# A change to a kernel

A Trainium2 kernel in raw Bass. Each change is traced through the code before it is run; then its result is given, and at the end why.

## The inputs

From the reference program:

~~~python
kernel_name = 'mk_conv_preact_d1_conv_nchw384_6276e6'
_drawn_inputs = setup_inputs
def setup_inputs(seed: int = 0):
    np.random.seed(seed)
    _w = jnp.asarray
    def _rec_inputs():
        import jax
        import jax.numpy as jnp
        _gk = jax.random.key(seed)
        x = -0.0001476 + 0.9999 * jax.random.normal(jax.random.fold_in(_gk, 1), (32, 384, 56, 56), jnp.float32)
        return x
    x = _rec_inputs()
    def _L0_conv_setup():
        import jax, jax.numpy as jnp
        import numpy as np
        C = 384
        def dwconv(x, w, pad_h, pad_w, stride=(1, 1)):
            return jax.lax.conv_general_dilated(x, w, window_strides=stride, padding=((pad_h, pad_h), (pad_w, pad_w)), dimension_numbers=('NCHW', 'OIHW', 'NCHW'), feature_group_count=C)
        key = jax.random.key(seed)
        ks = jax.random.split(key, 12)
        f = lambda k, shape: jax.random.normal(k, shape, dtype=jnp.float32) * 0.05
        return {'x': jax.random.normal(ks[0], (32, C, 56, 56), dtype=jnp.float32), 'w77': f(ks[1], (C, 1, 7, 7)), 'b77': f(ks[2], (C,)), 'w53': f(ks[3], (C, 1, 5, 3)), 'b53': f(ks[4], (C,)), 'w35': f(ks[5], (C, 1, 3, 5)), 'b35': f(ks[6], (C,)), 'w7w': f(ks[7], (C, 1, 1, 7)), 'w7h': f(ks[8], (C, 1, 7, 1)), 'w5w': f(ks[9], (C, 1, 1, 5)), 'w5h': f(ks[10], (C, 1, 5, 1))}
    _L0_conv_all = _L0_conv_setup()
    _L0_conv_in = {k: v for k, v in _L0_conv_all.items() if k in ('w77', 'b77', 'w53', 'b53', 'w35', 'b35', 'w7w', 'w7h', 'w5w', 'w5h', )}
    del _L0_conv_all
    return {
        "x": x,
        "L0_conv_w77": _L0_conv_in["w77"],
        "L0_conv_b77": _L0_conv_in["b77"],
        "L0_conv_w53": _L0_conv_in["w53"],
        "L0_conv_b53": _L0_conv_in["b53"],
        "L0_conv_w35": _L0_conv_in["w35"],
        "L0_conv_b35": _L0_conv_in["b35"],
        "L0_conv_w7w": _L0_conv_in["w7w"],
        "L0_conv_w7h": _L0_conv_in["w7h"],
        "L0_conv_w5w": _L0_conv_in["w5w"],
        "L0_conv_w5h": _L0_conv_in["w5h"],
    }
def setup_inputs(seed=0):
    import zlib
    import numpy as np
    out = dict(_drawn_inputs(seed))
    spreads = {}
    factors = {'L0_conv_w7w': 3.654, 'L0_conv_w7h': 3.761, 'L0_conv_w5w': 4.756, 'L0_conv_w5h': 4.898}
    for name, (base, spread) in spreads.items():
        noise = np.random.default_rng([zlib.crc32(name.encode()), seed]).standard_normal(out[name].shape)
        drawn = base * np.exp(spread * noise) if base else spread * noise
        out[name] = jnp.asarray(drawn.astype(out[name].dtype))
    for name, factor in factors.items():
        out[name] = (out[name] * factor).astype(out[name].dtype)
    return out
~~~

## The kernel

This version passes the check below. Parts that the changes do not touch are left out, as marked.

~~~python
import concourse.bass as bass
from concourse import mybir
from contextlib import ExitStack
def kernel_body(nc: bass.Bass, x, w77, b77, w53, b53, w35, b35, w7w, w7h, w5w, w5h, out):
    fp32 = mybir.dt.float32
    fp16 = mybir.dt.float16
    ALU = mybir.AluOpType
    ACT = mybir.ActivationFunctionType
    AX = mybir.AxisListType
    B, C, H, W = x.shape
    P = 128
    GROUPS = 32
    CG = C // GROUPS
    Q = P // B
    ROWS = H // Q
    PIX = ROWS * W
    PAD = 3
    TAPS = 2 * PAD + 1
    IR = ROWS + 2 * PAD
# ... lines 20 to 38 stand in the diff
    PER = PIX // STAT
    NSTAT = NCH * PER
    LATE = 2
    N_EARLY = 16
    SPREAD_AT = 4
    VAR_AT = 4
# ... lines 45 to 58 stand in the diff
            return ctx.enter_context(nc.sbuf_tensor(name, shape, dt))
        def sem(name):
            return ctx.enter_context(nc.semaphore(name))
# ... lines 62 to 88 stand in the diff
        spread = sb("spread", [P, Q, 3], fp32)
        quad = sb("quad", [P, Q, 3], fp32)
        image = sb("image", [P, B], fp32)
        same = sb("same", [P, P], fp32)
        mv = sb("mv", [P, 2], fp32)
        tmp = sb("tmp", [P, 4], fp32)
        root = sb("root", [P, 1], fp32)
        warm = sb("warm", [P, 2], fp32)
        pace = sb("pace", [P, 1], fp32)
        quarter = sb("quarter", [P, Q], fp32)
# ... lines 99 to 105 stand in the diff
        weights_loaded = sem("weights_loaded")
        strip_zeroed = sem("strip_zeroed")
        ident_zeroed = sem("ident_zeroed")
# ... lines 109 to 124 stand in the diff
        same_ready = sem("same_ready")
        spread_ready = sem("spread_ready")
        quad_ready = sem("quad_ready")
        stat_step = sem("stat_step")
        var_ready = sem("var_ready")
        root_ready = sem("root_ready")
        recip_ready = sem("recip_ready")
        scale_step = sem("scale_step")
# ... lines 133 to 144 stand in the diff
                eng.wait_ge(semaphore, value)
        def last_group(g):
            return g == GROUPS - 1
        def later(g, i, d):
            g2, i2 = g + (i + d) // CG, (i + d) % CG
            return g2, i2, g2 < GROUPS
        def x_rows(q):
# ... lines 152 to 160 stand in the diff
        ZERO_PARTS = [(0, 0, CHUNK), (0, CHUNK, CG)] + [(j, 0, CG) for j in range(1, XRING)]
        def zeroed_part(e):
# ... lines 163 to 172 stand in the diff
                for q in range(Q):
                    top, rows = x_rows(q)
                    at = (top - (q * ROWS - PAD)) * W
                    src = bass.AP(x.tensor, (g * CG + k * CHUNK) * H * W + top * W,
                                  [[C * H * W, B], [H * W, CHUNK], [1, rows * W]])
                    sp.dma_start(xin[q::Q, slot, k * CHUNK:(k + 1) * CHUNK, at:at + rows * W],
                                 src).then_inc(x_loaded[slot][k], 16)
            def store(g, slot, k):
                for q in range(Q):
                    dst = bass.AP(out.tensor, (g * CG + k * CHUNK) * H * W + q * PIX,
                                  [[C * H * W, B], [H * W, CHUNK], [1, PIX]])
                    sp.dma_start(dst, xin[q::Q, slot, k * CHUNK:(k + 1) * CHUNK, HALO:HALO + PIX]).then_inc(x_stored[k], 16)
            for e in range(AHEAD):
                part = zeroed_part(e)
                sp.wait_ge(above_zeroed, part)
                sp.wait_ge(below_zeroed, part)
                load(e // NCH, e // NCH, e % NCH)
            def steps(g):
                for k in range(NCH):
# ... lines 192 to 197 stand in the diff
                    g2, k2 = g + ahead // NCH, ahead % NCH
                    if g2 < GROUPS:
# ... lines 200 to 205 stand in the diff
                sp.wait_ge(x_stored[k], GROUPS * (16 * Q))
        @block.gpsimd
        def _(pool):
            for part, (j, i0, i1) in enumerate(ZERO_PARTS):
                nc.gpsimd.memset(xin[:, j, i0:i1, 0:HALO], 0.0).then_inc(above_zeroed, 1)
                if part == 0:
                    nc.gpsimd.memset(ident[:, :], 0.0).then_inc(ident_zeroed, 1)
# ... lines 213 to 232 stand in the diff
                nc.gpsimd.tensor_tensor(u, r0, r0, ALU.mult).then_inc(scale_step, 1)
                nc.gpsimd.tensor_tensor(nrm[:, 2:4], outside[:, :], mv[:, 0:1].to_broadcast([P, 2]),
                                        ALU.mult).then_inc(scale_step, 1)
                pool.wait_ge(scale_step, step + 2)
                nc.gpsimd.tensor_tensor(u, u, ve, ALU.mult).then_inc(scale_step, 1)
                pool.wait_ge(scale_step, step + 3)
                nc.gpsimd.tensor_scalar(u, u, -0.5 * XSCALE, 1.5 * XSCALE, ALU.mult, ALU.add).then_inc(scale_step, 1)
                pool.wait_ge(scale_step, step + 4)
                nc.gpsimd.tensor_tensor(nrm[:, 0:1], r0, u, ALU.mult).then_inc(scale_step, 1)
                pool.wait_ge(scale_step, step + 5)
                nc.gpsimd.tensor_scalar(nrm[:, 1:2], nrm[:, 0:1], mv[:, 0:1], -1.0, ALU.mult, ALU.mult).then_inc(norm_ready, 1)
            pool.wait_ge(outside_ready, 1)
            pool.wait_ge(recip_ready, 1)
            scale_and_shift(0)
# ... lines 247 to 262 stand in the diff
                late = 1 if g == 0 else 0
                for i in range(CG):
# ... lines 265 to 287 stand in the diff
        def _(act):
            def standard_deviation(g):
                act.wait_ge(var_ready, g + 1)
                nc.scalar.activation(root[:, :], tmp[:, 0:1], ACT.Sqrt).then_inc(root_ready, 1)
            def normalise(g, i):
# ... lines 293 to 337 stand in the diff
                    high(0, i - 2)
            high(0, 2)
            act.wait_ge(chan_loaded, 16)
            def steps(g):
                late = 1 if g == 0 else 0
                for i in range(CG):
                    second_half(g, i)
                    g2, i2, there = later(g, i, 4)
                    if there:
                        normalise(g2, i2)
                    g2, i2, there = later(g, i, 3)
                    if there:
                        high(g2, i2)
                    if not last_group(g):
                        if i - late == ROOT_AT:
# ... lines 353 to 356 left out
        def _(dve):
            done = [0]
            def link(ins):
                done[0] += 1
                ins.then_inc(setup_step, 1)
                dve.wait_ge(setup_step, done[0])
            for j, i0, i1 in ZERO_PARTS:
                nc.vector.memset(xin[:, j, i0:i1, HALO + PIX:SLOT], 0.0).then_inc(below_zeroed, 1)
            nc.vector.memset(warm[:, 0:1], 1.0).then_inc(warm_set, 1)
            link(nc.vector.memset(triple[:, 0:1], 1.0))
            dve.wait_ge(ident_ready, 1)
            nc.vector.tensor_reduce(image[:, :], ident[:, :].rearrange("p (b q) -> p b q", q=Q), AX.X, ALU.add)
            link(nc.vector.tensor_reduce(quarter[:, :], ident[:, :].rearrange("p (b q) -> p q b", q=Q), AX.X, ALU.add))
            nc.vector.tensor_copy(same[:, :].rearrange("p (b q) -> p b q", q=Q),
                                  image[:, :].unsqueeze(2).to_broadcast([P, B, Q])).then_inc(same_ready, 1)
            nc.vector.tensor_copy(outside[:, 0:1], quarter[:, 0:1])
            link(nc.vector.tensor_copy(outside[:, 1:2], quarter[:, Q - 1:Q]))
            nc.vector.tensor_scalar(inside[:, :], outside[:, :], -1.0, 1.0, ALU.mult, ALU.add).then_inc(outside_ready, 1)
            def statistics(g, s):
                k, part = s // PER, s % PER
                if s == 0:
                    wait(dve, triple_ready, g)
                if part == 0:
                    count = g // XRING + 1
                    dve.wait_ge(x_loaded[g % XRING][k], count * (16 * Q))
                at = HALO + part * STAT
                return nc.vector.bn_stats(bns[:, s, :], xin[:, g % XRING, k * CHUNK:(k + 1) * CHUNK, at:at + STAT])
            def aggregate(g):
# ... lines 385 to 387 left out
                dve.wait_ge(triple_ready, g + 1)
                nc.vector.tensor_tensor(spread[:, :, :], quarter[:, :].unsqueeze(2).to_broadcast([P, Q, 3]),
                                        triple[:, :].unsqueeze(1).to_broadcast([P, Q, 3]), ALU.mult).then_inc(spread_ready, 1)
            def take_quads():
                nc.vector.tensor_copy(quad[:, :, :].rearrange("p q v -> p (q v)"), qps).then_inc(stat_step, 1)
            def variance(g):
                dve.wait_ge(stat_step, g * N_STAT_STEPS + 2)
                nc.vector.memset(pace[:, :], 0.0)
                nc.vector.bn_aggr(mv[:, :], quad[:, :, :].rearrange("p q v -> p (q v)")).then_inc(stat_step, 1)
                dve.wait_ge(stat_step, g * N_STAT_STEPS + 3)
                nc.vector.tensor_scalar(ve, mv[:, 1:2], EPS, None, ALU.add).then_inc(var_ready, 1)
            def reciprocal(g):
                dve.wait_ge(root_ready, g + 1)
                nc.vector.reciprocal(r0, root[:, :]).then_inc(recip_ready, 1)
# ... lines 402 to 422 stand in the diff
            link(nc.vector.tensor_tensor(k77[:, :, 1:6, 1:6], k77[:, :, 1:6, 1:6], outer5[:, :, :, :], ALU.add))
# ... lines 424 to 442 stand in the diff
            aggregate(0)
            dve.wait_ge(quad_ready, 1)
            take_quads()
            variance(0)
# ... lines 447 to 452 stand in the diff
            def steps(g):
                first = g == 0
                late = 1 if first else 0
                more = [g + d < GROUPS for d in range(3)]
                if first:
                    pieces = [(1, s) for s in range(PER, NSTAT)] + [(2, s) for s in range(N_EARLY)]
                    a, b = NSTAT - PER, LATE + late + 1
                    upto = [a * (i + 1) // b if i < b else a + N_EARLY * max(0, i - 5) // (CG - 6) for i in range(CG)]
                else:
                    pieces = [(1, s) for s in range(N_EARLY, NSTAT)] + [(2, s) for s in range(N_EARLY)]
                    upto = [2, 4, 5, 7, 8, 9, 11, 13, 15, 17, 19, 21]
                for i in range(CG):
                    if more[1] and i - late == SPREAD_AT:
                        dve.wait_ge(half_done[0], g * CG + i + 1)
                        take_quads()
                    first_half(g, i)
                    if more[1] and i - late == VAR_AT:
                        variance(g + 1)
                    if more[1] and i - late == RECIP_AT:
                        reciprocal(g + 1)
                    for d, s in pieces[upto[i - 1] if i else 0:upto[i]]:
                        if more[d]:
                            last = statistics(g + d, s)
                    if more[1] and i - late == LATE:
                        last.then_inc(stat_step, 1)
                        aggregate(g + 1)
                    g2, i2, there = later(g, i, 2)
                    if there:
                        low(g2, i2)
            for g in range(GROUPS):
# ... lines 483 to 501 stand in the diff
                for h, (c0, c1) in enumerate(HALVES):
                    a, b = max(reach, c0), min(reach + OW, c1)
                    if a < b:
                        spans[h].append((t, a - c0, b - a, a - reach))
# ... lines 506 to 542 stand in the diff
            transpose(0, 1)
            def steps(g):
# ... lines 545 to 551 stand in the diff
_INS = ['x', 'L0_conv_w77', 'L0_conv_b77', 'L0_conv_w53', 'L0_conv_b53', 'L0_conv_w35', 'L0_conv_b35',
        'L0_conv_w7w', 'L0_conv_w7h', 'L0_conv_w5w', 'L0_conv_w5h']
def kernel(**inputs):
    import numpy as _np
    import concourse.bacc as _bacc
    from concourse import mybir as _mybir
    from concourse.bass_utils import run_bass_kernel_spmd as _run
    nc = _bacc.Bacc("TRN2", target_bir_lowering=False, num_devices=1)
    arrays, args = {}, []
    for name in _INS:
        a = _np.asarray(inputs[name])
        if a.ndim == 4 and name != 'x':
            a = a[:, :, ::-1, ::-1]
        a = _np.ascontiguousarray(a)
        arrays[f"in_{name}_dram"] = a
        args.append(nc.dram_tensor(f"in_{name}_dram", a.shape, _mybir.dt.from_np(a.dtype), kind="ExternalInput").ap())
    shape = arrays["in_x_dram"].shape
    args.append(nc.dram_tensor("out_0_dram", shape, _mybir.dt.float32, kind="ExternalOutput").ap())
# ... lines 570 to 572 left out
~~~

## The check

Each version is built for the chip and then run in the instruction-level simulator with its race detector on. The run must end, and the outputs must be finite and agree with the reference within bounds. A version can fail by a data race, a semaphore race, a deadlock, NaN or inf, wrong values, a read of memory that it has not written, or a refusal by the build. The simulator fills memory that was never written with NaN and refuses most reads of bytes that still belong to an earlier tile. The race detector takes semaphore waits and drains, with what follows from them, as order. Queue order serves between TensorE's matmuls and transposes, except in the row-tile case below; on another engine it does not order a compute instruction's write after an earlier compute instruction's read, whatever the distance. It also counts as data races, when nothing orders them, two engines on one PSUM bank and 32-partition quadrant, reads included; two matmuls from different row tiles of one tiling mode into one bank and quadrant; and two Pool instructions in which different Q7 cores both read or both write the same 16 partitions, the cores being counted from each operand's start partition. A wait on an engine's compute instruction covers its earlier compute instructions. Most reads of SBUF or PSUM bytes last written under another tensor's name are refused, padding included.

## Change 1, to the kernel above

~~~diff
--- before.py
+++ after.py
@@ -20,19 +20,30 @@
     HALO = PAD * W
     SLOT = IR * W
     TW = 6
-    NT = -(-W // TW)
+    NT = W // TW
     KP = IR * TW
     ZP = NT * KP
-    REST = W - (NT - 1) * TW
+    REST = W - NT * TW
+    RP = IR * REST
+    KR = 3 * RP
+    RW = REST + PAD
+    KB = KP + 2
+    CONST_AT = 96
+    NT_ACT = 6
     OW = TW + 2 * PAD
-    BAND = IR * OW
+    CHUNK = 4
+    NCH = CG // CHUNK
+    LINE = CHUNK * 2 * OW
+    RLINE = CHUNK * (RW + 1)
+    RECORD = IR * LINE
+    RUN = ROWS * LINE
+    RRECORD = 3 * REST * IR * RLINE
+    RRUN = ROWS * RLINE
     SPLIT = 29
     WIDE = 9
     HALVES = ((SPLIT, W), (0, SPLIT))
     BANK = 512
-    CB = C // P
-    CHUNK = 4
-    NCH = CG // CHUNK
+    NB = C // CHUNK
     XRING = 3
     AHEAD = XRING * NCH - 1
     STAT = 112
@@ -45,14 +56,17 @@
     ROOT_AT = 4
     RECIP_AT = 5
     SCALE_AT = 5
-    PAD_AT = 6
+    PAD_STEPS = {6: (0, 0), 7: (0, 1), 9: (1, 0), 10: (1, 1)}
+    PAD_STEPS_LAST = {1: (2, 0), 2: (2, 1)}
     N_STAT_STEPS = 3
     N_SCALE_STEPS = 5
     EPS = 1e-5
     XSCALE = 256.0
     KSCALE = 16384.0
-    taps_strip = nc.dram_tensor("taps_strip", [C * 2 * BAND + BAND], fp16, kind="Internal").ap()
-    chan_dram = nc.dram_tensor("chan_dram", [2, C], fp32, kind="Internal").ap()
+    taps_strip = nc.dram_tensor("taps_strip", [(NB + 1) * RECORD], fp16, kind="Internal").ap()
+    rest_strip = nc.dram_tensor("rest_strip", [(NB + 1) * RRECORD], fp16, kind="Internal").ap()
+    bias_strip = nc.dram_tensor("bias_strip", [2, NB, RUN], fp16, kind="Internal").ap()
+    chan_dram = nc.dram_tensor("chan_dram", [C], fp32, kind="Internal").ap()
     ctx = ExitStack()
     with ctx:
         def sb(name, shape, dt):
@@ -62,27 +76,35 @@
         with ExitStack() as early:
             def sb_early(name, shape, dt):
                 return early.enter_context(nc.sbuf_tensor(name, shape, dt))
-            k77 = sb_early("k77", [P, CB, TAPS, TAPS], fp32)
-            k53 = sb_early("k53", [P, CB, 5, 3], fp32)
-            k35 = sb_early("k35", [P, CB, 3, 5], fp32)
-            k7w = sb_early("k7w", [P, CB, 7], fp32)
-            k7h = sb_early("k7h", [P, CB, 7], fp32)
-            k5w = sb_early("k5w", [P, CB, 5], fp32)
-            k5h = sb_early("k5h", [P, CB, 5], fp32)
-            bia = sb_early("bia", [P, 3, CB], fp32)
-            outer7 = sb_early("outer7", [P, CB, 7, 7], fp32)
-            outer5 = sb_early("outer5", [P, CB, 5, 5], fp32)
-            kabs = sb_early("kabs", [P, CB, TAPS * TAPS], fp32)
-            kmax = sb_early("kmax", [P, CB], fp32)
-            krec = sb_early("krec", [P, CB], fp32)
-            chcol = sb_early("chcol", [P, 2, CB], fp32)
-            strip = sb_early("strip", [P, CB, 2, BAND], fp16)
-        y = sb("y", [P, 2, PIX], fp32)
+            k77 = sb_early("k77", [NB, CHUNK, TAPS, TAPS], fp32)
+            k53 = sb_early("k53", [NB, CHUNK, 5, 3], fp32)
+            k35 = sb_early("k35", [NB, CHUNK, 3, 5], fp32)
+            k7w = sb_early("k7w", [NB, CHUNK, 7], fp32)
+            k7h = sb_early("k7h", [NB, CHUNK, 7], fp32)
+            k5w = sb_early("k5w", [NB, CHUNK, 5], fp32)
+            k5h = sb_early("k5h", [NB, CHUNK, 5], fp32)
+            bia = sb_early("bia", [NB, 3, CHUNK], fp32)
+            outer7 = sb_early("outer7", [NB, CHUNK, 7, 7], fp32)
+            outer5 = sb_early("outer5", [NB, CHUNK, 5, 5], fp32)
+            kabs = sb_early("kabs", [NB, CHUNK, TAPS * TAPS], fp32)
+            kmax = sb_early("kmax", [NB, CHUNK], fp32)
+            krec = sb_early("krec", [NB, CHUNK], fp32)
+            bhi = sb_early("bhi", [NB, CHUNK], fp16)
+            blo = sb_early("blo", [NB, CHUNK], fp16)
+            chcol = sb_early("chcol", [NB, CHUNK], fp32)
+            strip = sb_early("strip", [NB, IR, CHUNK, 2, OW], fp16)
+            rstrip = sb_early("rstrip", [NB, 3, REST, IR, CHUNK, RW + 1], fp16)
+            bstrip = sb_early("bstrip", [NB, 2, ROWS, CHUNK, 2, OW], fp16)
+        y = sb("y", [P, 2, ROWS * SPLIT], fp32)
+        z = sb("z", [P, 2, ZP], fp32)
+        xL = sb("xL", [P, 3, NT * P], fp16)
         xin = sb("xin", [P, XRING, CG, SLOT], fp32)
-        z = sb("z", [P, 2, ZP], fp32)
-        xT = sb("xT", [P, 3, 2, NT * P], fp16)
-        band = sb("band", [P, CG, 2, BAND], fp16)
-        chan = sb("chan", [P, 2, C], fp32)
+        zf = sb("zf", [P, CHUNK, RP], fp32)
+        zr = sb("zr", [P, 2, CHUNK, KR], fp16)
+        xT = sb("xT", [P, 3, (NT + 1) * P], fp16)
+        band = sb("band", [P, NCH, ROWS, CHUNK, 2, OW], fp16)
+        rband = sb("rband", [P, NCH, ROWS, CHUNK, RW + 1], fp16)
+        chan = sb("chan", [P, C], fp32)
         norm = sb("norm", [P, XRING, 4], fp32)
         bns = sb("bns", [P, NSTAT, 6], fp32)
         triple = sb("triple", [P, 3], fp32)
@@ -99,7 +121,8 @@
         outside = sb("outside", [P, 2], fp32)
         inside = sb("inside", [P, 2], fp32)
         ident = sb("ident", [P, P], fp32)
-        tail = sb("tail", [1, BAND], fp16)
+        ident16 = sb("ident16", [P, P], fp16)
+        ones_at = sb("ones_at", [P, 2], fp32)
         tps = ctx.enter_context(nc.psum_tensor("tps", [P, 2, 3 * BANK], fp32))
         cps = ctx.enter_context(nc.psum_tensor("cps", [P, 2, BANK], fp32))
         qps = cps[:, 0, BANK - 3 * Q:BANK]
@@ -109,16 +132,25 @@
         ident_ready = sem("ident_ready")
         setup_step = sem("setup_step")
         strip_ready = sem("strip_ready")
+        bias_ready = sem("bias_ready")
+        bstrip_zeroed = sem("bstrip_zeroed")
+        bstrip_ready = sem("bstrip_ready")
+        rstrip_zeroed = sem("rstrip_zeroed")
+        rstrip_ready = sem("rstrip_ready")
+        const_step = sem("const_step")
+        const_ready = sem("const_ready")
+        copy_ready = sem("copy_ready")
         chcol_ready = sem("chcol_ready")
         strip_saved = sem("strip_saved")
         chan_saved = sem("chan_saved")
+        bias_saved = sem("bias_saved")
+        rest_saved = sem("rest_saved")
         chan_loaded = sem("chan_loaded")
         x_loaded = [[sem(f"x_loaded{j}_{k}") for k in range(NCH)] for j in range(XRING)]
         x_stored = [sem(f"x_stored{k}") for k in range(NCH)]
         band_loaded = [sem(f"band_loaded{k}") for k in range(NCH)]
         above_zeroed = sem("above_zeroed")
         below_zeroed = sem("below_zeroed")
-        z_zeroed = sem("z_zeroed")
         warm_set = sem("warm_set")
         outside_ready = sem("outside_ready")
         triple_ready = sem("triple_ready")
@@ -133,12 +165,15 @@
         norm_ready = sem("norm_ready")
         pad_ready = sem("pad_ready")
         z_ready = sem("z_ready")
+        z_last_ready = sem("z_last_ready")
+        rest_step = sem("rest_step")
         rest_ready = sem("rest_ready")
         transposed = sem("transposed")
         hi_ready = sem("hi_ready")
         lo_ready = sem("lo_ready")
         half_done = [sem(f"half_done{h}") for h in range(2)]
-        y_ready = [sem(f"y_ready{h}") for h in range(2)]
+        first_done = sem("first_done")
+        y_ready = sem("y_ready")
         sum_done = sem("sum_done")
         def wait(eng, semaphore, value):
             if value > 0:
@@ -152,9 +187,20 @@
             top = max(0, q * ROWS - PAD)
             return top, min(H, (q + 1) * ROWS + PAD) - top
         ve, r0, u = tmp[:, 0:1], tmp[:, 1:2], tmp[:, 2:3]
-        def y_half(n_slot, h):
+        def x_half(slot, i, h):
             c0, c1 = HALVES[h]
-            return y[:, n_slot, :].rearrange("p (r w) -> p r w", w=W)[:, :, c0:c1]
+            return xin[:, slot, i, HALO:HALO + PIX].rearrange("p (r w) -> p r w", w=W)[:, :, c0:c1]
+        def z_tiles(n, t0, t1):
+            tiles = z[:, n % 2, :]
+            return bass.AP(tiles.tensor, tiles.offset + t1 * KP - 1, [tiles.ap[0], [-KP, t1 - t0], [-TW, IR], [-1, TW]])
+        def x_tiles(slot, i, t0, t1):
+            rows = xin[:, slot, i, :].rearrange("p (r w) -> p r w", w=W)[:, :, W - t1 * TW:W - t0 * TW]
+            return rows.rearrange("p r (t c) -> p t r c", c=TW)
+        def wait_saved(eng):
+            eng.wait_ge(strip_saved, 32)
+            eng.wait_ge(chan_saved, 16)
+            eng.wait_ge(rest_saved, 32)
+            eng.wait_ge(bias_saved, 16)
         def c_half(h):
             c0, c1 = HALVES[h]
             return cps[:, h, 0:ROWS * (c1 - c0)].rearrange("p (r w) -> p r w", w=c1 - c0)
@@ -163,10 +209,17 @@
             return 1 if e == 0 else e // NCH + 2
         block = ctx.enter_context(nc.Block())
         def load_band(eng, g, k):
-            n = CHUNK * 2 * BAND
-            dst = band[0:KP, k * CHUNK:(k + 1) * CHUNK, :, :].rearrange("p c a n -> p (c a n)")
-            eng.dma_start(dst, bass.AP(taps_strip.tensor, (g * CG + k * CHUNK) * 2 * BAND,
-                                      [[OW, IR], [1, TW], [1, n]])).then_inc(band_loaded[k], 16)
+            dst = band[0:KP, k, :, :, :, :].rearrange("p r c a w -> p (r c a w)")
+            eng.dma_start(dst, bass.AP(taps_strip.tensor, (g * NCH + k) * RECORD,
+                                      [[LINE, IR], [1, TW], [1, RUN]])).then_inc(band_loaded[k], 16)
+        def load_bias(eng, g, k):
+            dst = band[KP:KB, k, :, :, :, :].rearrange("p r c a w -> p (r c a w)")
+            eng.dma_start(dst, bass.AP(bias_strip.tensor, (g * NCH + k) * RUN,
+                                      [[NB * RUN, 2], [1, RUN]])).then_inc(band_loaded[k], 16)
+        def load_rest(eng, g, k):
+            dst = rband[0:KR, k, :, :, :].rearrange("p r c w -> p (r c w)")
+            eng.dma_start(dst, bass.AP(rest_strip.tensor, (g * NCH + k) * RRECORD,
+                                      [[RLINE, KR], [1, RRUN]])).then_inc(band_loaded[k], 16)
         @block.sync
         def _(sp):
             def load(g, slot, k):
@@ -192,6 +245,7 @@
                     if not last_group(g):
                         wait(sp, half_done[1], g * CG + (k + 1) * CHUNK)
                         load_band(sp, g + 1, k)
+                    wait(sp, first_done, g * CG + (k + 1) * CHUNK)
                     wait(sp, sum_done, g * CG + (k + 1) * CHUNK)
                     store(g, g % XRING, k)
                     ahead = k + AHEAD
@@ -200,6 +254,9 @@
                         before = g if k else g - 1
                         wait(sp, x_stored[(k - 1) % NCH], (before + 1) * (16 * Q))
                         load(g2, g2 % XRING, k2)
+                    if not last_group(g):
+                        load_bias(sp, g + 1, k)
+                        load_rest(sp, g + 1, k)
             for g in range(GROUPS):
                 steps(g)
             for k in range(NCH):
@@ -213,20 +270,55 @@
                     pool.wait_ge(ident_zeroed, 1)
                     nc.gpsimd.affine_select(out=ident[:, :], in_=ident[:, :], compare_op=ALU.not_equal, fill=1.0,
                                             base=0, pattern=[[-1, P]], channel_multiplier=1).then_inc(ident_ready, 1)
-            nc.gpsimd.memset(tail[:, :], 0.0)
-            nc.gpsimd.memset(strip[:, :, :, :], 0.0).then_inc(strip_zeroed, 1)
-            nc.gpsimd.memset(z[:, :, :], 0.0).then_inc(z_zeroed, 1)
+            nc.gpsimd.memset(strip[:, :, :, :, :], 0.0).then_inc(strip_zeroed, 1)
+            nc.gpsimd.memset(rstrip[:, :, :, :, :, :], 0.0).then_inc(rstrip_zeroed, 1)
+            nc.gpsimd.memset(bstrip[:, :, :, :, :, :], 0.0).then_inc(bstrip_zeroed, 1)
+            pool.wait_ge(ident_ready, 1)
+            nc.gpsimd.tensor_copy(ident16[:, :], ident[:, :]).then_inc(copy_ready, 1)
+            nc.gpsimd.tensor_scalar(ones_at[:, 0:1], ident[:, KP:KP + 1], XSCALE, None, ALU.mult).then_inc(const_step, 1)
+            pool.wait_ge(const_step, 1)
+            nc.gpsimd.tensor_scalar(ones_at[:, 1:2], ident[:, KP + 1:KP + 2], XSCALE, ones_at[:, 0:1],
+                                    ALU.mult, ALU.add).then_inc(const_step, 1)
+            pool.wait_ge(const_step, 2)
+            nc.gpsimd.tensor_copy(xT[CONST_AT:P, :, 0:(NT - 1) * P],
+                                  ones_at[CONST_AT:P, 0:1].unsqueeze(2).to_broadcast([P - CONST_AT, 3, (NT - 1) * P]))
+            nc.gpsimd.tensor_copy(xT[CONST_AT:P, :, (NT - 1) * P:NT * P],
+                                  ones_at[CONST_AT:P, 1:2].unsqueeze(2).to_broadcast([P - CONST_AT, 3, P])).then_inc(const_ready, 1)
+            pool.wait_ge(rstrip_zeroed, 1)
+            pool.wait_ge(strip_ready, 1)
+            for part, kind in enumerate((0, 1, 0)):
+                for w in range(REST):
+                    taps = strip[:, IR - TAPS:, :, kind, OW - TAPS + PAD - w:]
+                    filled = nc.gpsimd.tensor_copy(rstrip[:, part, w, IR - TAPS:, :, 0:TAPS - PAD + w], taps)
+            filled.then_inc(rstrip_ready, 1)
             def pads(g, k, side):
                 at = (HALO + PIX) * side
                 rows = xin[:, g % XRING, k * CHUNK:(k + 1) * CHUNK, at:at + HALO]
                 nc.gpsimd.tensor_scalar(rows, rows, inside[:, side:side + 1],
                                         norm[:, g % XRING, 2 + side:3 + side], ALU.mult, ALU.add).then_inc(pad_ready, 1)
-            def normalise_rest(g, i):
-                cols = z[:, i % 2, :]
-                cols = bass.AP(cols.tensor, cols.offset + (NT - 1) * KP + (IR - 1) * TW + REST - 1,
-                               [cols.ap[0], [-TW, IR], [-1, REST]])
-                nc.gpsimd.tensor_scalar(cols, xin[:, g % XRING, i, :].rearrange("p (r w) -> p r w", w=W)[:, :, 0:REST],
-                                        norm[:, g % XRING, 0:1], norm[:, g % XRING, 1:2], ALU.mult, ALU.add).then_inc(rest_ready, 1)
+            def normalise_last(g, i):
+                n = g * CG + i
+                pool.wait_ge(pad_ready, (g * NCH + (i // CHUNK + 1)) * 2)
+                wait(pool, transposed, n - 1)
+                nc.gpsimd.tensor_scalar(z_tiles(n, NT_ACT, NT), x_tiles(g % XRING, i, NT_ACT, NT),
+                                        norm[:, g % XRING, 0:1], norm[:, g % XRING, 1:2], ALU.mult, ALU.add).then_inc(z_last_ready, 1)
+            def rest_high(g, k):
+                chunk = g * NCH + k
+                pool.wait_ge(pad_ready, (chunk + 1) * 2)
+                cols = zf[:, :, :]
+                cols = bass.AP(cols.tensor, cols.offset + IR - 1, [cols.ap[0], [RP, CHUNK], [-1, IR], [IR, REST]])
+                rows = xin[:, g % XRING, k * CHUNK:(k + 1) * CHUNK, :].rearrange("p i (r w) -> p i r w", w=W)[:, :, :, 0:REST]
+                nc.gpsimd.tensor_scalar(cols, rows, norm[:, g % XRING, 0:1], norm[:, g % XRING, 1:2],
+                                        ALU.mult, ALU.add).then_inc(rest_step, 1)
+                wait(pool, transposed, (chunk - 1) * CHUNK)
+                pool.wait_ge(rest_step, 2 * chunk + 1)
+                nc.gpsimd.tensor_copy(zr[:, chunk % 2, :, 0:2 * RP].rearrange("p i (a b) -> p i a b", b=RP),
+                                      zf[:, :, :].unsqueeze(2).to_broadcast([P, CHUNK, 2, RP])).then_inc(rest_step, 1)
+            def rest_low(g, k):
+                chunk = g * NCH + k
+                pool.wait_ge(rest_step, 2 * chunk + 2)
+                nc.gpsimd.tensor_tensor(zr[:, chunk % 2, :, 2 * RP:3 * RP], zf[:, :, :], zr[:, chunk % 2, :, 0:RP],
+                                        ALU.subtract).then_inc(rest_ready, 1)
             def scale_and_shift(g):
                 step = g * N_SCALE_STEPS
                 nrm = norm[:, g % XRING, :]
@@ -247,16 +339,16 @@
             pool.wait_ge(norm_ready, 1)
             pads(0, 0, 0)
             pads(0, 0, 1)
-            pool.wait_ge(pad_ready, 2)
-            pool.wait_ge(z_zeroed, 1)
-            normalise_rest(0, 0)
-            normalise_rest(0, 1)
+            wait_saved(pool)
+            nc.gpsimd.memset(xL[CONST_AT:P, :, :], 0.0).then_inc(const_ready, 1)
+            normalise_last(0, 0)
+            rest_high(0, 0)
+            rest_low(0, 0)
+            normalise_last(0, 1)
             pads(0, 1, 0)
             pads(0, 1, 1)
-            pool.wait_ge(transposed, 1)
-            normalise_rest(0, 2)
-            pool.wait_ge(transposed, 2)
-            normalise_rest(0, 3)
+            normalise_last(0, 2)
+            normalise_last(0, 3)
             pads(0, 2, 0)
             pads(0, 2, 1)
             def steps(g):
@@ -265,23 +357,22 @@
                     n = g * CG + i
                     g2, i2, there = later(g, i, 4)
                     if there:
-                        pool.wait_ge(pad_ready, (g2 * NCH + (i2 // CHUNK + 1)) * 2)
-                        pool.wait_ge(transposed, n + 3)
-                    padded = i >= PAD_AT and not last_group(g)
-                    scaled = i - late == SCALE_AT and not last_group(g)
-                    if scaled:
+                        normalise_last(g2, i2)
+                        if i2 % CHUNK == 0:
+                            rest_high(g2, i2 // CHUNK)
+                    pool.wait_ge(y_ready, n + 1)
+                    xs = x_half(g % XRING, i, 1)
+                    nc.gpsimd.tensor_tensor(xs, xs, y[:, i % 2, :].rearrange("p (r w) -> p r w", w=SPLIT), ALU.add).then_inc(sum_done, 1)
+                    if there and i2 % CHUNK == 0:
+                        rest_low(g2, i2 // CHUNK)
+                    if i - late == SCALE_AT and not last_group(g):
                         pool.wait_ge(recip_ready, g + 2)
-                    for h in range(2):
-                        pool.wait_ge(y_ready[h], n + 1)
-                    xs = xin[:, g % XRING, i, HALO:HALO + PIX]
-                    nc.gpsimd.tensor_tensor(xs, xs, y[:, i % 2, :], ALU.add).then_inc(sum_done, 1)
-                    if there:
-                        normalise_rest(g2, i2)
-                    if scaled:
                         scale_and_shift(g + 1)
-                    if padded:
                         pool.wait_ge(norm_ready, g + 2)
-                        pads(g + 1, (i - PAD_AT) // 2, (i - PAD_AT) % 2)
+                    if not last_group(g) and i in PAD_STEPS:
+                        pads(g + 1, *PAD_STEPS[i])
+                    if g > 0 and i in PAD_STEPS_LAST:
+                        pads(g, *PAD_STEPS_LAST[i])
             for g in range(GROUPS):
                 steps(g)
         @block.scalar
@@ -293,45 +384,62 @@
                 n = g * CG + i
                 act.wait_ge(pad_ready, (g * NCH + (i // CHUNK + 1)) * 2)
                 wait(act, transposed, n - 1)
-                tiles = z[:, i % 2, :]
-                tiles = bass.AP(tiles.tensor, tiles.offset + (NT - 1) * KP - 1, [tiles.ap[0], [-KP, NT - 1], [-TW, IR], [-1, TW]])
-                rows = xin[:, g % XRING, i, :].rearrange("p (r w) -> p r w", w=W)[:, :, REST:W]
-                nc.scalar.activation(tiles, rows.rearrange("p r (t c) -> p t r c", c=TW), ACT.Identity,
+                nc.scalar.activation(z_tiles(n, 0, NT_ACT), x_tiles(g % XRING, i, 0, NT_ACT), ACT.Identity,
                                      bias=norm[:, g % XRING, 1:2], scale=norm[:, g % XRING, 0:1]).then_inc(z_ready, 1)
             def high(g, i):
                 n = g * CG + i
                 act.wait_ge(transposed, n + 1)
                 wait(act, half_done[1], n - 2)
-                nc.scalar.activation(xT[0:KP, i % 3, 0, :], tps[0:KP, i % 2, 0:NT * P], ACT.Copy).then_inc(hi_ready, 1)
+                nc.scalar.activation(xT[0:KP, i % 3, :], tps[0:KP, i % 2, 0:(NT + 1) * P], ACT.Copy).then_inc(hi_ready, 1)
             def second_half(g, i):
                 n = g * CG + i
                 act.wait_ge(half_done[1], n + 1)
                 wait(act, sum_done, n - 1)
-                nc.scalar.activation(y_half(i % 2, 1), c_half(1), ACT.Identity, bias=chan[:, 1, n:n + 1],
-                                     scale=chan[:, 0, n:n + 1]).then_inc(y_ready[1], 1)
+                nc.scalar.activation(y[:, i % 2, :].rearrange("p (r w) -> p r w", w=SPLIT), c_half(1), ACT.Identity,
+                                     scale=chan[:, n:n + 1]).then_inc(y_ready, 1)
             small = [(k77[:, :, :, :], w77, 49), (k53[:, :, :, :], w53, 15), (k35[:, :, :, :], w35, 15),
                      (k7w[:, :, :], w7w, 7), (k7h[:, :, :], w7h, 7), (k5w[:, :, :], w5w, 5), (k5h[:, :, :], w5h, 5),
                      (bia[:, 0, :], b77, 1), (bia[:, 1, :], b53, 1), (bia[:, 2, :], b35, 1)]
             for dst, src, n in small:
-                act.dma_start(dst, bass.AP(src.tensor, 0, [[CB * n, P], [1, CB * n]])).then_inc(weights_loaded, 16)
+                act.dma_start(dst, bass.AP(src.tensor, 0, [[CHUNK * n, NB], [1, CHUNK * n]])).then_inc(weights_loaded, 16)
             act.wait_ge(warm_set, 1)
             nc.scalar.activation(warm[:, 1:2], warm[:, 0:1], ACT.Sqrt)
             act.wait_ge(strip_ready, 1)
             act.wait_ge(strip_zeroed, 1)
-            act.dma_start(bass.AP(taps_strip.tensor, 0, [[CB * 2 * BAND, P], [1, CB * 2 * BAND]]),
-                          strip[:, :, :, :]).then_inc(strip_saved, 16)
-            act.dma_start(bass.AP(taps_strip.tensor, C * 2 * BAND, [[BAND, 1], [1, BAND]]),
-                          tail[:, :]).then_inc(strip_saved, 16)
+            act.dma_start(bass.AP(taps_strip.tensor, 0, [[RECORD, NB], [1, RECORD]]),
+                          strip[:, :, :, :, :]).then_inc(strip_saved, 16)
+            act.dma_start(bass.AP(taps_strip.tensor, NB * RECORD, [[LINE, 1], [1, (IR - TAPS) * LINE + TW]]),
+                          strip[0:1, :, :, :, :].rearrange("p r c a w -> p (r c a w)")[:, 0:(IR - TAPS) * LINE + TW]).then_inc(strip_saved, 16)
             act.wait_ge(chcol_ready, 1)
-            act.dma_start(bass.AP(chan_dram.tensor, 0, [[CB, P], [C, 2], [1, CB]]), chcol[:, :, :]).then_inc(chan_saved, 16)
+            act.dma_start(bass.AP(chan_dram.tensor, 0, [[CHUNK, NB], [1, CHUNK]]), chcol[:, :]).then_inc(chan_saved, 16)
+            act.wait_ge(bias_ready, 1)
+            act.wait_ge(bstrip_zeroed, 1)
+            for row, (o0, o1) in enumerate([(PAD, PAD + TW), (PAD - REST, PAD)]):
+                for part, value in enumerate((bhi, blo)):
+                    filled = nc.scalar.activation(bstrip[:, row, :, :, part, o0:o1],
+                                                  value[:, :].unsqueeze(1).unsqueeze(3).to_broadcast([NB, ROWS, CHUNK, o1 - o0]), ACT.Copy)
+            filled.then_inc(bstrip_ready, 1)
+            act.wait_ge(bstrip_ready, 1)
+            act.dma_start(bass.AP(bias_strip.tensor, 0, [[RUN, NB], [NB * RUN, 2], [1, RUN]]),
+                          bstrip[:, :, :, :, :, :]).then_inc(bias_saved, 16)
+            act.wait_ge(rstrip_ready, 1)
+            act.dma_start(bass.AP(rest_strip.tensor, 0, [[RRECORD, NB], [1, RRECORD]]),
+                          rstrip[:, :, :, :, :, :]).then_inc(rest_saved, 16)
+            act.dma_start(bass.AP(rest_strip.tensor, NB * RRECORD, [[RLINE, 1], [1, (IR - TAPS) * RLINE]]),
+                          rstrip[0:1, :, :, :, :, :].rearrange("p b v r c w -> p (b v r c w)")[:, 0:(IR - TAPS) * RLINE]).then_inc(rest_saved, 16)
             act.wait_ge(strip_saved, 32)
             load_band(act, 0, 0)
             act.wait_ge(chan_saved, 16)
-            act.dma_start(chan[:, :, :], bass.AP(chan_dram.tensor, 0, [[0, P], [1, 2 * C]])).then_inc(chan_loaded, 16)
+            act.dma_start(chan[:, :], bass.AP(chan_dram.tensor, 0, [[0, P], [1, C]])).then_inc(chan_loaded, 16)
+            wait_saved(act)
+            load_bias(act, 0, 0)
+            load_rest(act, 0, 0)
             for k in range(1, NCH):
                 load_band(act, 0, k)
+                load_bias(act, 0, k)
+                load_rest(act, 0, k)
             standard_deviation(0)
-            act.wait_ge(z_zeroed, 1)
+            act.wait_ge(const_ready, 2)
             for i in range(4):
                 normalise(0, i)
                 if i >= 2:
@@ -402,21 +510,21 @@
             def low(g, i):
                 n = g * CG + i
                 dve.wait_ge(hi_ready, n + 1)
-                nc.vector.tensor_tensor(xT[0:KP, i % 3, 1, :], tps[0:KP, i % 2, 0:NT * P], xT[0:KP, i % 3, 0, :],
+                nc.vector.tensor_tensor(xL[0:KP, i % 3, :], tps[0:KP, i % 2, 0:NT * P], xT[0:KP, i % 3, 0:NT * P],
                                         ALU.subtract).then_inc(lo_ready, 1)
             def first_half(g, i):
                 n = g * CG + i
                 dve.wait_ge(half_done[0], n + 1)
-                wait(dve, sum_done, n - 1)
-                nc.vector.tensor_scalar(y_half(i % 2, 0), c_half(0), chan[:, 0, n:n + 1], chan[:, 1, n:n + 1],
-                                        ALU.mult, ALU.add).then_inc(y_ready[0], 1)
+                xs = x_half(g % XRING, i, 0)
+                nc.vector.scalar_tensor_tensor(out=xs, in0=c_half(0), scalar=chan[:, n:n + 1], in1=xs,
+                                               op0=ALU.mult, op1=ALU.add).then_inc(first_done, 1)
             for s in range(PER):
                 statistics(0, s)
             dve.wait_ge(weights_loaded, 160)
-            nc.vector.tensor_tensor(outer7[:, :, :, :], k7h[:, :, :].unsqueeze(3).to_broadcast([P, CB, 7, 7]),
-                                    k7w[:, :, :].unsqueeze(2).to_broadcast([P, CB, 7, 7]), ALU.mult)
-            link(nc.vector.tensor_tensor(outer5[:, :, :, :], k5h[:, :, :].unsqueeze(3).to_broadcast([P, CB, 5, 5]),
-                                         k5w[:, :, :].unsqueeze(2).to_broadcast([P, CB, 5, 5]), ALU.mult))
+            nc.vector.tensor_tensor(outer7[:, :, :, :], k7h[:, :, :].unsqueeze(3).to_broadcast([NB, CHUNK, 7, 7]),
+                                    k7w[:, :, :].unsqueeze(2).to_broadcast([NB, CHUNK, 7, 7]), ALU.mult)
+            link(nc.vector.tensor_tensor(outer5[:, :, :, :], k5h[:, :, :].unsqueeze(3).to_broadcast([NB, CHUNK, 5, 5]),
+                                         k5w[:, :, :].unsqueeze(2).to_broadcast([NB, CHUNK, 5, 5]), ALU.mult))
             link(nc.vector.tensor_tensor(k77[:, :, 1:6, 2:5], k77[:, :, 1:6, 2:5], k53[:, :, :, :], ALU.add))
             link(nc.vector.tensor_tensor(k77[:, :, 2:5, 1:6], k77[:, :, 2:5, 1:6], k35[:, :, :, :], ALU.add))
             link(nc.vector.tensor_tensor(k77[:, :, :, :], k77[:, :, :, :], outer7[:, :, :, :], ALU.add))
@@ -424,19 +532,24 @@
             flat = k77[:, :, :, :].rearrange("p c a b -> p c (a b)")
             link(nc.vector.scalar_tensor_tensor(out=kabs[:, :, :], in0=flat, scalar=-1.0, in1=flat, op0=ALU.mult, op1=ALU.max))
             link(nc.vector.tensor_reduce(kmax[:, :], kabs[:, :, :], AX.X, ALU.max))
+            link(nc.vector.tensor_tensor(bia[:, 0, :], bia[:, 0, :], bia[:, 1, :], ALU.add))
+            link(nc.vector.tensor_tensor(bia[:, 0, :], bia[:, 0, :], bia[:, 2, :], ALU.add))
+            link(nc.vector.scalar_tensor_tensor(out=bia[:, 1, :], in0=bia[:, 0, :], scalar=-1.0, in1=bia[:, 0, :],
+                                                op0=ALU.mult, op1=ALU.max))
+            link(nc.vector.tensor_tensor(kmax[:, :], kmax[:, :], bia[:, 1, :], ALU.max))
             link(nc.vector.tensor_scalar(kmax[:, :], kmax[:, :], 1e-30, None, ALU.max))
             link(nc.vector.reciprocal(krec[:, :], kmax[:, :]))
             link(nc.vector.tensor_scalar(krec[:, :], krec[:, :], KSCALE, None, ALU.mult))
-            link(nc.vector.tensor_tensor(kabs[:, :, :], flat, krec[:, :].unsqueeze(2).to_broadcast([P, CB, 49]), ALU.mult))
+            link(nc.vector.tensor_tensor(kabs[:, :, :], flat, krec[:, :].unsqueeze(2).to_broadcast([NB, CHUNK, 49]), ALU.mult))
             dve.wait_ge(strip_zeroed, 1)
-            hi, lo = [strip[:, :, part, :].rearrange("p c (a b) -> p c a b", b=OW)[:, :, IR - TAPS:, OW - TAPS:]
-                      for part in range(2)]
+            hi, lo = [strip[:, IR - TAPS:, :, part, OW - TAPS:].rearrange("p a c b -> p c a b") for part in range(2)]
             scaled = kabs[:, :, :].rearrange("p c (a b) -> p c a b", b=TAPS)
             link(nc.vector.tensor_copy(hi, scaled))
             nc.vector.tensor_tensor(lo, scaled, hi, ALU.subtract).then_inc(strip_ready, 1)
-            nc.vector.tensor_scalar(chcol[:, 0, :], kmax[:, :], 1.0 / (KSCALE * XSCALE), None, ALU.mult)
-            link(nc.vector.tensor_tensor(bia[:, 0, :], bia[:, 0, :], bia[:, 1, :], ALU.add))
-            nc.vector.tensor_tensor(chcol[:, 1, :], bia[:, 0, :], bia[:, 2, :], ALU.add).then_inc(chcol_ready, 1)
+            nc.vector.tensor_scalar(chcol[:, :], kmax[:, :], 1.0 / (KSCALE * XSCALE), None, ALU.mult).then_inc(chcol_ready, 1)
+            link(nc.vector.tensor_tensor(bia[:, 0, :], bia[:, 0, :], krec[:, :], ALU.mult))
+            link(nc.vector.tensor_copy(bhi[:, :], bia[:, 0, :]))
+            nc.vector.tensor_tensor(blo[:, :], bia[:, 0, :], bhi[:, :], ALU.subtract).then_inc(bias_ready, 1)
             for s in range(PER, NSTAT):
                 last = statistics(0, s)
             last.then_inc(stat_step, 1)
@@ -447,6 +560,7 @@
             reciprocal(0)
             for s in range(PER):
                 statistics(1, s)
+            dve.wait_ge(const_ready, 2)
             low(0, 0)
             low(0, 1)
             dve.wait_ge(chan_loaded, 16)
@@ -483,19 +597,23 @@
                 steps(g)
         @block.tensor
         def _(pe):
-            def transpose_begin(g, i):
-                n = g * CG + i
-                pe.wait_ge(z_ready, n + 1)
-                pe.wait_ge(rest_ready, n + 1)
-                wait(pe, lo_ready, n - 1)
-            def transpose_tile(i, t):
-                tile = nc.tensor.transpose(tps[0:KP, i % 2, t * P:(t + 1) * P], z[:, i % 2, t * KP:(t + 1) * KP], ident[:, :])
-                if t == NT - 1:
-                    tile.then_inc(transposed, 1)
+            def transpose_tile(g, i, t):
+                n = g * CG + i
+                if t == 0:
+                    pe.wait_ge(z_ready, n + 1)
+                    wait(pe, lo_ready, n - 1)
+                if t == NT_ACT:
+                    pe.wait_ge(z_last_ready, n + 1)
+                if t == NT:
+                    chunk = n // CHUNK
+                    pe.wait_ge(rest_ready, chunk + 1)
+                    nc.tensor.matmul(tps[0:KR, i % 2, NT * P:(NT + 1) * P], zr[:, chunk % 2, i % CHUNK, :], ident16[:, :],
+                                     start=True, stop=True).then_inc(transposed, 1)
+                else:
+                    nc.tensor.transpose(tps[0:KP, i % 2, t * P:(t + 1) * P], z[:, i % 2, t * KP:(t + 1) * KP], ident[:, :])
             def transpose(g, i):
-                transpose_begin(g, i)
-                for t in range(NT):
-                    transpose_tile(i, t)
+                for t in range(NT + 1):
+                    transpose_tile(g, i, t)
             spans = [[], []]
             for t in range(NT):
                 reach = W - (t + 1) * TW - PAD
@@ -506,37 +624,43 @@
             def convolve(g, i, share):
                 n = g * CG + i
                 g2, i2, there = later(g, i, 2)
-                tiles = list(range(NT)) if there else []
+                tiles = list(range(NT + 1)) if there else []
+                mats = [band[0:KB, i // CHUNK, :, i % CHUNK, part, :] for part in range(2)]
+                rest = rband[0:KR, i // CHUNK, :, i % CHUNK, 0:RW]
                 pe.wait_ge(hi_ready, n + 1)
                 for h in range(2):
-                    wait(pe, y_ready[h], n)
+                    if h == 0:
+                        wait(pe, first_done, n)
+                    else:
+                        wait(pe, y_ready, n)
                     dst = c_half(h)
-                    mats = [band[0:KP, i, part, :].rearrange("p (r w) -> p r w", w=OW)[:, 0:ROWS, :] for part in range(2)]
                     for t, col, cols, off in spans[h]:
                         for part in range(2):
-                            nc.tensor.matmul(dst[:, :, col:col + cols], xT[0:KP, i % 3, 0, t * P:(t + 1) * P],
+                            nc.tensor.matmul(dst[:, :, col:col + cols], xT[0:KB, i % 3, t * P:(t + 1) * P],
                                              mats[part][:, :, off:off + cols], start=(t, part) == (spans[h][0][0], 0), stop=False,
                                              skip_group_check=True)
                             if tiles and cols >= WIDE:
-                                if tiles[0] == 0:
-                                    transpose_begin(g2, i2)
-                                transpose_tile(i2, tiles.pop(0))
+                                transpose_tile(g2, i2, tiles.pop(0))
+                    if h == 1:
+                        nc.tensor.matmul(dst[:, :, 0:RW], xT[0:KR, i % 3, NT * P:(NT + 1) * P], rest, start=False, stop=False,
+                                         skip_group_check=True)
                     if h == 0 and share:
                         share_triples(g + 1, False)
                     pe.wait_ge(lo_ready, n + 1)
                     for t, col, cols, off in spans[h]:
-                        last = nc.tensor.matmul(dst[:, :, col:col + cols], xT[0:KP, i % 3, 1, t * P:(t + 1) * P],
+                        last = nc.tensor.matmul(dst[:, :, col:col + cols], xL[0:KB, i % 3, t * P:(t + 1) * P],
                                                 mats[0][:, :, off:off + cols], start=False, stop=t == spans[h][-1][0],
                                                 skip_group_check=True)
                         if t == spans[h][-1][0]:
                             last.then_inc(half_done[h], 1)
                         elif tiles and cols >= WIDE:
-                            transpose_tile(i2, tiles.pop(0))
+                            transpose_tile(g2, i2, tiles.pop(0))
             def share_triples(g, start):
                 pe.wait_ge(spread_ready, g + 1)
                 return nc.tensor.matmul(qps, same[:, :], spread[:, :, :].rearrange("p q v -> p (q v)"),
                                         start=start, stop=True, skip_group_check=True)
             pe.wait_ge(ident_ready, 1)
+            pe.wait_ge(copy_ready, 1)
             pe.wait_ge(same_ready, 1)
             share_triples(0, True).then_inc(quad_ready, 1)
             transpose(0, 0)
@@ -545,7 +669,7 @@
                 late = 1 if g == 0 else 0
                 for i in range(CG):
                     if i % CHUNK == 0:
-                        pe.wait_ge(band_loaded[i // CHUNK], (g + 1) * 16)
+                        pe.wait_ge(band_loaded[i // CHUNK], (g + 1) * 3 * 16)
                     convolve(g, i, i - late == SPREAD_AT and not last_group(g))
             for g in range(GROUPS):
                 steps(g)
~~~

### Trace

1. Hunks in order.
 - Constants: NT 10→9, REST 2, KP 120, KR 120, KB 122, RECORD 1920, RUN 1344, RRECORD 2880, RRUN 336, NB 96. Three DRAM strips are used.
 - SBUF: early tensors go to 96 partitions, with rstrip and bstrip new. y shrinks. xL, zf, zr, rband, ident16 and ones_at are new.
 - Semaphores: const_*, rest_*, z_last_ready, first_done and several saved/ready ones.
 - SP: stores also wait for first_done; bias and rest loads are added.
 - Pool: constants, rstrip, normalise_last, rest_high/rest_low, and the half-width sum.
 - ACT: six tiles, strip saves, bias fill. DVE: in-place first_half, bias scaling, xL.
 - PE: tenth tile by fp16 matmul, rest matmul, K=122.

2. Space.
 - y 3248, z 8640, xL 6912, xin 161280, zf 640, zr 1920, xT 7680, band 8064, rband 2016 and chan 1536 sum to 201936. The rest adds about 2.1 KB, giving about 204 KB against about 212,800 bytes. It fits.
 - Early tensors: the small ones 3728, strip 3840, rstrip 5760, bstrip 5376, total 18704. xin starts at 3248+8640+6912 = 18800. Packed, the early area lies under y, z and xL only, with 96 bytes to spare. Whether raw allocations are rounded up is not shown, so nothing rests on it.

3. Band strip reads. Partition (r', c) reads from r'*96+c for 1344 elements. The largest index is 19*96+5+1343 = 3172 = 1920+1252, and the tail writes 1254 elements, so it is written. Index 1252 is line 13, position 4, before the first tap at 5, so it is zero.

4. Rest strip. The last read is 119*24+335 = 3191 = 2880+311, and the tail is 312 elements. For w=0 the slice starts at strip position 8 (tap 3), length 4; for w=1 at 7, length 5. Both match outputs 0..3 and 0..4. Parts (0,1,0) pair x-hi, x-hi, x-lo with k-hi, k-lo, k-hi. zf stores w*20+(19-r), the line order of rstrip.

5. Bias. Row 120 holds 256 in all nine tiles and hits o 3..8, the tile's six columns. Tile 8 has reach -1; row 121 hits o 1,2, columns 0 and 1. xL rows 120 and 121 are zero, so the low pass adds no bias. chcol undoes 16384*256. Values are right.

6. PSUM. Ten tiles use 1280 of 1536 columns. Tile 9 shares the third bank with tile 8; `start=True` clears bits, not data. tps takes six banks and cps two. PE rewrites tps after lo_ready n-1, which follows ACT's read through hi_ready. c_half(0) waits for first_done n, and convolve(0,0) is ordered after take_quads through variance, reciprocal, norm_ready, z_ready and hi_ready.

7. Do ten tiles fit into the slots of one convolve? Half 0 has widths 9,12,12,12,6: eight slots in the high pass and four more in the low. They fit.

8. Deadlock? Pool step n waits for transposed n+3, produced in convolve n, whose z_last_ready was given at step n-2. Channel 4's tile 9 needs chunk 1 in convolve 2; rest_low(0,1) runs at Pool step 0 after y_ready 1. Channel 8 needs chunk 2 in convolve 6; rest_low runs at step 4. No cycle appears.

9. Is zf overwritten while rest_low still reads it? For chunk 2, normalise_last(0,8) first waits for transposed 7. Transposed 5 already needs rest_ready 2, which covers rest_low(0,1). zr reuse waits for (chunk-1)*4 transposes. rest_step counts 2 per chunk, as waited.

10. In-place xin. DVE writes columns 29..55 after half_done[0] n+1, which implies the z, z_last and rest reads of that channel. Pool writes 0..28 after y_ready n+1. SP stores after both. PAD_STEPS gives four increments in group g and two at i=1,2 of g+1, before channel 8 at i=4. Band loads give 48 per chunk and group, matching `(g + 1) * 3 * 16`.

11. Reuse of early bytes. Pool's wait_saved precedes z and xL writes; ACT's precedes its own; DVE's low waits for const_ready 2, after that memset. Last readers are covered by the saved semaphores.

12. Pool core assignment. The check counts cores from each operand's start partition, so an operand at 96 is served by cores 0 and 1, a full one by cores 6 and 7 on the same partitions. The Trainium skill's GPSIMD Engine Reference says consecutive Pool instructions are no barrier between cores. Three places start at 96.
 - The two xT const copies: const_step 2 covers everything before them. Afterwards rstrip copies touch partitions 0..95 only. scale_and_shift(0) waits for recip_ready, whose chain passes through ACT's wait on rstrip_ready, which covers the copies. Ordered.
 - `nc.gpsimd.memset(xL[CONST_AT:P, :, :], 0.0)`: just before it stand `pads(0, 0, 0)` and `pads(0, 0, 1)`, full-partition writes of xin with cores 6 and 7 on 96..127. Between them is only wait_saved(pool): strip_saved, chan_saved, rest_saved, bias_saved. ACT issues those DMAs before any wait on pad_ready, so none follows from pads. pad_ready is waited for only afterwards, in normalise_last.
 - After the memset: normalise_last(0,0) waits for pad_ready 2 and no transposed count (n-1 is negative), then writes z on all partitions with cores 6 and 7. Nothing waits on const_ready in Pool, so the memset with cores 0 and 1 on 96..127 is unordered with it too.

13. Do distinct bytes (xL against xin or z) save it? The check names two Pool instructions whose different cores both write the same 16 partitions, and counts even two reads, so byte overlap is not its criterion as stated. Both pairs meet it on every run.

14. Weighing. Arithmetic, space, PSUM and semaphore counts close. The open place is the xL memset, unordered with the pads before it and normalise_last after it. The forecast is a data race during setup. The remaining doubt is whether the detector insists on shared bytes.

Verdict before the run: it fails with a data race (chance of passing: 36 in 100).

### Result

The version failed with a data race.

~~~text
RaceCondition: Single-core race (core 0)
WRITE(xin) without proper synchronization with prior op WRITE(bstrip) which is Pool instruction #14, but this WRITE is only synchronized with Pool instructions through #5. The current op is SDMA packets on HWDGE queue of SP (qSPDynamicHW) engines 0,1,2,3,4,5,6,7,8,9,10,11,12,13,14,15 (#1 on engine 0).
Prior Instruction I-1503 :  PL Memset out=[dt.float16@bstrip_set:[[2688, 96], [1, 2688]]] mode=Const constant=0  update:S[bstrip_zeroed]++1
Current Instruction I-55 :  SP DMACopy out=[dt.float32@xin_set+40320:[[161280, 32], [1120, 4], [1, 1120]]] in=[dt.float32@in_x_dram_set+616:[[1204224, 32], [3136, 4], [1, 1120]]] queue=qSPDynamicHW mode=Copy oob_is_err=True cce_op=AluOpType.bypass single_packet=False ant_dge_precooked=False  update:S[x_loaded0_0]+=16
~~~

## Trying a fix

SP's x load into `xin` slot 0 writes bytes that Pool instruction #14, the `bstrip` memset, wrote. The DMA is ordered after Pool only through #5. The change's early tensors count 18704 bytes against 18800 below `xin`. Rounding each raw allocation up to 32 bytes, which the overlap makes likely, gives 18976 against 18816, so `bstrip`, the last early tensor, ends 160 bytes inside `xin`. A wait would delay the loads that should run beside setup. More room below `xin` is needed instead: `zf`, 640 bytes, is first written after `wait_saved(pool)`, so it can stand there. Separately, step 12's `xL` memset, on cores 0 and 1, is unordered with the pads before and `normalise_last` after, on cores 6 and 7. It needs a wait on each side.

~~~diff
--- before.py
+++ after.py
@@ -99,6 +99,6 @@
         z = sb("z", [P, 2, ZP], fp32)
         xL = sb("xL", [P, 3, NT * P], fp16)
+        zf = sb("zf", [P, CHUNK, RP], fp32)
         xin = sb("xin", [P, XRING, CG, SLOT], fp32)
-        zf = sb("zf", [P, CHUNK, RP], fp32)
         zr = sb("zr", [P, 2, CHUNK, KR], fp16)
         xT = sb("xT", [P, 3, (NT + 1) * P], fp16)
@@ -341,5 +341,7 @@
             pads(0, 0, 1)
             wait_saved(pool)
+            pool.wait_ge(pad_ready, 2)
             nc.gpsimd.memset(xL[CONST_AT:P, :, :], 0.0).then_inc(const_ready, 1)
+            pool.wait_ge(const_ready, 2)
             normalise_last(0, 0)
             rest_high(0, 0)
~~~

`xin` now starts at about 19456 bytes, beyond 18976 and also beyond 19328, the end with 64-byte rounding. The space total is unchanged, and `zf` is written only after every saved semaphore. The two Pool waits count increments already issued, 2 of `pad_ready` and 2 of `const_ready`, so they cannot deadlock. The remaining risk is a later fault that the early stop hid, in reuse of buffers or in values; the recount found none. Chance of passing: 77 in 100.

The patched version passed the check.

The pass confirms that with `zf` below `xin` the x loads no longer meet `bstrip`; it does not confirm the 32-byte rounding, and the patched version was not run on a chip. The move cures the fault without adding a wait. The two Pool waits around the `xL` memset supply the order that the check's Q7 rule asks for. They were not tested alone, so that hunk is not proven.

## Why change 1 failed

The deciding rule, from the check, is that writes to shared bytes on two engines need a wait between them. Before the change the early tensors took 5676 bytes, 5888 with each rounded up to 32, under a `y` of 6272, so they never reached `xin` and its loads needed no wait on the use of those tensors.

The second fault falls under the check's rule on Pool: two instructions in which different Q7 cores write the same 16 partitions need order, and queue order does not give it.

A chip could be harmed by the first. The Trainium skill's page "Trainium Architecture — The Big Picture" says that engines run in parallel and synchronize only through semaphores. Zeros or bias values can replace x, or x can enter `bias_strip`.

The trace in hindsight. The outcome was forecast rightly, a data race during setup, but for a wrong cause: step 12 blamed the `xL` memset, which the message does not name.

Step 2's "lies under y, z and xL only, with 96 bytes to spare" is false in the built layout. The unpadded sums are right, but packing was assumed. The doubt about rounding was raised there and dropped, although no wait protected `xin` if it came true.

Step 11's "Last readers are covered by the saved semaphores" is false for `xin`, whose loads wait for none of them. Step 14's "space" does not close.

The second fault of step 12 meets the check's Q7 rule as stated, but was not run alone. The patched version orders the memset on both sides, so its pass does not show whether the detector would have reported it.

To carry over. When buffers are resized over a freed early region, add both sides with per-tensor rounding. For every later tensor the region may reach, check that its first writer, DMA loads included, waits for the early tensors' last use.
